# A change to a kernel

A Trainium2 kernel in raw Bass. Each change is traced through the code before it is run; then its result is given, and at the end why.

## The inputs

From the reference program:

~~~python
kernel_name = 'mk_cond_seq_d4_seqx_r8_7ae296'
~~~

The reference program's inputs, by name, type and shape:

~~~text
x: float32 [32, 128, 144]
cond_1152: float32 [32, 144]
L0_cond_g1: float32 [1]
L0_cond_g2: float32 [1]
L0_cond_qkv_w: float32 [432, 144]
L0_cond_qkv_b: float32 [432]
L0_cond_qg: float32 [1]
L0_cond_kg: float32 [1]
L0_cond_proj_w: float32 [144, 144]
L0_cond_proj_b: float32 [144]
L0_cond_fc1_w: float32 [576, 144]
L0_cond_fc1_b: float32 [576]
L0_cond_fc2_w: float32 [144, 576]
L0_cond_fc2_b: float32 [144]
L0_cond_ada_w: float32 [864, 144]
L0_cond_ada_b: float32 [864]
L1_cond_w_qkv: float32 [144, 432]
L1_cond_b_qkv: float32 [432]
L1_cond_w_proj: float32 [144, 144]
L1_cond_b_proj: float32 [144]
L1_cond_w_fc1: float32 [144, 576]
L1_cond_b_fc1: float32 [576]
L1_cond_w_fc2: float32 [576, 144]
L1_cond_b_fc2: float32 [144]
L1_cond_w_ada: float32 [144, 864]
L1_cond_b_ada: float32 [864]
L2_cond_qkv_w: float32 [144, 432]
L2_cond_qkv_b: float32 [432]
L2_cond_out_w: float32 [144, 144]
L2_cond_out_b: float32 [144]
L2_cond_w1: float32 [144, 576]
L2_cond_b1: float32 [576]
L2_cond_w2: float32 [576, 144]
L2_cond_b2: float32 [144]
L2_cond_ada_w: float32 [144, 864]
L2_cond_ada_b: float32 [864]
L3_cond_qkv_w: float32 [144, 432]
L3_cond_qkv_b: float32 [432]
L3_cond_proj_w: float32 [144, 144]
L3_cond_proj_b: float32 [144]
L3_cond_fc1_w: float32 [144, 576]
L3_cond_fc1_b: float32 [576]
L3_cond_fc2_w: float32 [576, 144]
L3_cond_fc2_b: float32 [144]
L3_cond_ada_w: float32 [144, 864]
L3_cond_ada_b: float32 [864]
~~~

## The kernel

This version passes the check below. Parts that the changes do not touch are left out, as marked.

~~~python
from contextlib import ExitStack
import concourse.bass as bass
from concourse import mybir
F32 = mybir.dt.float32
BF16 = mybir.dt.bfloat16
ALU = mybir.AluOpType
ACT = mybir.ActivationFunctionType
AX_X = mybir.AxisListType.X
LAYERS = 4
FLOW = "aaat"
KINDS = "a" * LAYERS
SEQS, TOK, DIM = 32, 128, 144
HEADS = 16
# ... lines 14 to 19 left out
GB = 4
GT = GB * TOK
GROUPS = SEQS // GB
NG = LAYERS * GROUPS
QKM = 96
QKT = 2 * DIM // QKM
# ... lines 26 to 39 left out
CHUNKS = HEADS // CH
STEPS = GB * CHUNKS
# ... lines 42 to 44 left out
def layer_of(g):
    return g // GROUPS
def flow_of(g):
    return FLOW[layer_of(g)]
# ... lines 49 to 62 left out
def uses_of(g):
    J, L = g + 1, g + 2
    early = J < NG and flow_of(J) == "t"
# ... lines 66 to 85 left out
CONSTS = 4 + 1 + QKM // HEADS + 2 + 1 + 1
MASKS = 6 + 4 + 3
PER_GROUP = {
# ... lines 89 to 94 left out
    "qk_done": QKT, "qk_taken": QKT, "qk_high": QKT, "qk_mid": QKT, "qk_low": QKT,
    "v_done": 2, "v_ready": 2,
    "score_done": STEPS, "max_done": STEPS, "max_high": GB, "max_low": GB,
    "mT_done": GB, "mT_copied": GB,
    "st_done": STEPS, "exp_done": STEPS, "pv_done": STEPS,
# ... lines 100 to 104 left out
    "qk_rest": QKT, "qk_sq": QKT, "norm_done": 1, "norm_max": 1, "norm_ln": 1, "norm_exp": 1, "norm_y2": 1, "norm_t": 1,
    "norm_y": 1, "spread_done": QKT, "qk_scaled": QKT,
# ... lines 107 to 125 left out
def blocks_kernel(nc, t, out):
    ctx = ExitStack()
    with ctx:
# ... lines 129 to 158 left out
        part_high = sb("part_high", [QKM, QKT, GT], BF16)
        part_mid = sb("part_mid", [QKM, QKT, GT], BF16)
        part_low = sb("part_low", [QKM, QKT, GT], BF16)
        qk_rest = sb("qk_rest", [QKM, QKT, GT])
# ... lines 163 to 184 left out
        pick = sb("pick", [QKM, QKT, 2 * HEADS])
        spread = sb("spread", [2 * HEADS, 2 * DIM])
        head_gain = sb("head_gain", [2 * HEADS, 1])
        norm_room = sb("norm_room", [128, 2 * HALF_STACK])
        n0 = QKT * GT
        qk_raw = norm_room[0:QKM, 0:n0].rearrange("p (t n) -> p t n", t=QKT)
        norm2 = norm_room[0:2 * HEADS, n0:n0 + GT]
        norm_y = norm_room[0:2 * HEADS, n0 + GT:n0 + 3 * GT].rearrange("p (i n) -> p i n", i=2)
# ... lines 193 to 221 left out
        score_bank = [ps(f"score_bank{i}") for i in range(2)]
        st_bank = [ps(f"st_bank{i}") for i in range(2)]
        o_bank = [ps(f"o_bank{i}") for i in range(2)]
        lin = [ps(f"lin{i}") for i in range(2)]
        mod_banks = (lin, score_bank, st_bank, o_bank)
# ... lines 227 to 235 left out
        def need(eng, name, g, k):
            unit, n = (1, PER_GROUP[name]) if name in PER_GROUP else (16, PER_GROUP_DMA[name])
            if name in TOKEN_ONLY:
                g = g - FIRST_TOKEN_GROUP
            value = unit * (n * g + k + 1)
            if value > 0:
                eng.wait_ge(S[name], value)
# ... lines 243 to 251 left out
        def half_of(g, b, c):
            return c // 2 if flow_of(g) == "a" else b // 2
        def score_columns(s, g, b, c, j, rows):
            at = half_of(g, b, c) * HALF
            room = stack[g % 2][s][at:at + rows, :]
            if flow_of(g) == "a":
# ... lines 258 to 260 left out
        def _(eng):
# ... lines 262 to 279 left out
            def load_gates(g):
                at = first_seq(g)
                for w in range(2):
                    src = gates_dram[layer_of(g), w, at:at + GB].rearrange("b n -> (b n)")
                    eng.dma_start(gates[:, w, :, :].rearrange("p b n -> p (b n)"), src.partition_broadcast(128))\
                       .then_inc(S["gates_loaded"], 16)
            def store_parts(L):
                for i, (part, ready) in enumerate(((part_high, "qk_high"), (part_mid, "qk_mid"),
                                                   (part_low, "qk_low"))):
                    need(eng, ready, L, QKT - 1)
                    if i == 0:
                        need(eng, "stack_loaded", L - 1, STACK_LOADS - 1)
                    for s, T, p0, p1 in ((0, 0, 0, QKM), (0, 1, 0, DIM - QKM), (1, 1, DIM - QKM, QKM), (1, 2, 0, QKM)):
# ... lines 293 to 295 left out
                        r = at[0] * DIM + T * QKM + p0 - s * DIM
# ... lines 297 to 305 left out
            def load_stack(L):
                need(eng, "parts_stored", L, LAST_STORE)
                if flow_of(L) == "a":
                    need(eng, "st_done", L - 2, STEPS - 1)
# ... lines 310 to 329 left out
                    n = i % 2 * TOK
                    eng.dma_start(v_dram[i // 2, :, n:n + TOK, :].rearrange("h t d -> t h d"),
                                  v_tok[:, i, :].rearrange("p (h d) -> p h d", d=HD)).then_inc(S["v_stored"], 16)
                need(eng, "v_stored", J, GB - 1)
                need(eng, "v_mixed", J - 1, 1)
                eng.dma_start(v_mix[:, :, :].rearrange("p (f b) n -> p f (b n)", f=2),
                              v_dram.rearrange("f h t d -> f (h t d)").rearrange("f (r c) -> r f c", r=128))\
                   .then_inc(S["v_loaded"], 16)
            def load_max(g, b):
                need(eng, "mT_copied", g, b)
                if b == 0:
                    need(eng, "stack_loaded", g, STACK_LOADS - 1)
                for f in range(2):
                    at = b // 2 * HALF + f * HEADS
                    row = f * HALF + MAX_ROW
                    eng.dma_start(stack[g % 2][0][row:row + 2, :].rearrange("r (h n) -> r h n", n=GT)
                                  [:, :, b * TOK:(b + 1) * TOK], max_T[at:at + HEADS, b, :]).then_inc(S[f"m_loaded{b}"], 16)
            load_gates(0)
            eng.wait_ge(setup["pads"], 32)
            eng.wait_ge(setup["mods_done"], LAYERS)
            store_parts(0)
            load_stack(0)
            def body(g):
                J, L = g + 1, g + 2
                if g >= 0 and flow_of(g) == "a":
                    load_max(g, 2)
                    load_max(g, 3)
                if J < NG and flow_of(J) == "t":
                    mix_values(J)
                if L < NG:
                    if L == FIRST_TOKEN_GROUP:
                        mask_on(L)
                    store_parts(L)
                    if L == 1:
                        eng.wait_ge(setup["split"], 7 * LAYERS)
                    load_stack(L)
                if J < NG and flow_of(J) == "a":
                    load_max(J, 0)
                    load_max(J, 1)
                if g < 0:
                    return
                need(eng, "x_mlp", g, 1)
                if layer_of(g) == LAYERS - 1:
                    at = first_seq(g)
                    eng.dma_start(out[at:at + GB].rearrange("b t d -> t b d"), x[:, at:at + GB, :])\
                       .then_inc(setup["out"], 16)
                if J < NG:
                    load_gates(J)
            for g in range(-1, NG):
                body(g)
            eng.wait_ge(setup["out"], 16 * GROUPS)
        @block.gpsimd
        def _(eng):
            eng.memset(ident[:, :], 0.0).then_inc(setup["const"], 1)
            eng.memset(pick[:, :, :], 0.0).then_inc(setup["const"], 1)
            eng.memset(spread[:, :], 0.0).then_inc(setup["const"], 1)
            eng.memset(neg_half[:, :], -0.5).then_inc(setup["const"], 1)
            eng.wait_ge(setup["const"], 4)
            eng.affine_select(out=ident[:, :], in_=ident[:, :], compare_op=ALU.not_equal, fill=1.0,
                              base=0, pattern=[[-1, 128]], channel_multiplier=1).then_inc(setup["const"], 1)
            heads = pick[:, :, :].rearrange("p t (s h) -> p t s h", s=2)
            for a in range(QKM // HEADS):
                eng.affine_select(out=heads, in_=heads, compare_op=ALU.not_equal, fill=1.0, base=-a * HEADS,
                                  pattern=[[0, QKT], [0, 2], [-1, HEADS]], channel_multiplier=1)\
                   .then_inc(setup["const"], 1)
                eng.wait_ge(setup["const"], 6 + a)
            eng.affine_select(out=heads[:, :, 0, :], in_=heads[:, :, 0, :], compare_op=ALU.is_ge, fill=0.0,
                              base=DIM - 1, pattern=[[-QKM, QKT], [0, HEADS]], channel_multiplier=-1)\
               .then_inc(setup["const"], 1)
            eng.affine_select(out=heads[:, :, 1, :], in_=heads[:, :, 1, :], compare_op=ALU.is_ge, fill=0.0,
                              base=-DIM, pattern=[[QKM, QKT], [0, HEADS]], channel_multiplier=1)\
               .then_inc(setup["const"], 1)
            rows = spread[:, :].rearrange("m (s d h) -> m s d h", s=2, d=HD)
# ... lines 403 to 411 left out
            for i, first in enumerate((0, HEADS // 2, HALF, HALF + HEADS // 2)):
                eng.affine_select(out=minus, in_=minus, compare_op=ALU.not_equal, fill=-1.0, base=-first,
# ... lines 414 to 424 left out
            def mods_of(g, i):
# ... lines 426 to 429 left out
                eng.tensor_copy(mods[i][:, :, :], mod_main[:, layer_of(g), 2 * i:2 * i + 2, at:at + GB])\
                   .then_inc(S[name], 1)
                eng.tensor_copy(mods_rem[i][:, :, :], mod_rem[:, layer_of(g), 2 * i:2 * i + 2, at:at + GB])\
                   .then_inc(S[name], 1)
            def rstd_of(g, i, h=0):
                piece = Piece(i, h)
                need(eng, ("n1_var", "n2_var")[i], g, piece.var + 2)
                need(eng, ("n1_ready", "n2_ready")[i], g - 1, piece.normed)
                eng.tensor_tensor(rstd[i][:, piece.here], var[i][:, piece.here], neg_half[:, piece.here], ALU.pow)\
                   .then_inc(S[("n1_rstd", "n2_rstd")[i]], 1)
# ... lines 440 to 442 left out
            def lows(L):
                for T in range(QKT):
                    need(eng, "qk_mid", L, T)
                    if T == 0:
                        need(eng, "parts_stored", L - 1, LAST_STORE)
                    eng.tensor_tensor(part_low[:, T, :], qk_rest[:, T, :], part_mid[:, T, :], ALU.subtract)\
                       .then_inc(S["qk_low"], 1)
            def reorder(J):
                need(eng, "stack_loaded", J, STACK_LOADS - 1)
                need(eng, "st_done", J - 2, STEPS - 1)
                for s in range(2):
                    eng.tensor_copy(stack[J % 2][s].rearrange("p (c m) -> p c m", m=TOK),
                                    stage[s].rearrange("p (m c) -> p c m", m=TOK)).then_inc(S["reordered"], 1)
            eng.wait_ge(setup["mods_kept"], 2 * LAYERS + 1)
            mods_of(0, 0)
            rstd_of(0, 0)
            rstd_of(1, 0)
            lows(0)
            def body(g):
                J, L, M = g + 1, g + 2, g + 3
                if L < NG:
                    mods_of(L, 0)
                if g >= 0:
                    mods_of(g, 1)
                if J < NG and flow_of(J) == "t":
                    reorder(J)
                if L < NG and layer_of(L):
                    lows(L)
                if M < NG:
# ... lines 472 to 482 stand in the diff
        @block.scalar
        def _(eng):
            eng.wait_ge(setup["c"], 32)
            eng.activation(c_exp[:, 0, :], cT[:, :], ACT.Exp, scale=-1.0).then_inc(setup["c_exp"], 1)
            eng.activation(c_exp_rem[:, 0, :], cT_rem[0:REM, :], ACT.Exp, scale=-1.0)\
               .then_inc(setup["c_exp"], 1)
            for h in range(4):
                n = SEQS // 4
                eng.dma_start(x[:, h * n:(h + 1) * n, :], t["x"][h * n:(h + 1) * n].rearrange("b t d -> t b d"))\
                   .then_inc(setup["x"], 16)
            eng.dma_start(part_of[:, :], t["part_of"]).then_inc(setup["part_of"], 16)
            eng.wait_ge(setup["stage_clear"], 1 + LAYERS)
            for l in range(LAYERS):
                for r in (0, MID_ROW):
                    src = t[f"h_w{l}"][128:DIM, :].rearrange("(o r) n -> o r n", o=1).broadcast_to([3, REM, W_COLS])
                    eng.dma_start(w_stage[l][r:r + 3 * REM, :], src).then_inc(setup[f"staged{l}"], 16)
                eng.dma_start(w_stage[l][BIAS_ROW:BIAS_ROW + 3, :], t[f"h_w{l}"][DIM, :].partition_broadcast(3))\
                   .then_inc(setup[f"staged{l}"], 16)
                done = setup["weights" if l else "weights_first"]
                eng.dma_start(w_h[l][:, :], t[f"h_w{l}"][0:128, :]).then_inc(done, 16)
                eng.dma_start(w_o[l][:, :], t[f"o_w{l}"][0:128, :]).then_inc(done, 16)
                eng.dma_start(w_o_rem[l][O_ROW:O_ROW + REM + 1, :], t[f"o_w{l}"][128:DIM + 1, :]).then_inc(done, 16)
                eng.dma_start(w_f2[l][:, 0:4, :], t[f"f2_w{l}"][0:512, :].rearrange("(t p) n -> p t n", p=128))\
                   .then_inc(done, 16)
                eng.dma_start(w_f2[l][0:65, 4, :], t[f"f2_w{l}"][512:HIDDEN + 1, :]).then_inc(done, 16)
# ... lines 508 to 515 left out
            def modulated(g, i, h=0):
# ... lines 517 to 525 left out
                flow = "a" if i else flow_of(g)
# ... lines 527 to 538 left out
            def squares(L, T):
                need(eng, "qk_taken", L, T)
                if T == 0:
                    need(eng, "qk_low", L - 1, QKT - 1)
                eng.activation(qk_sq[:, T, :], qk_raw[:, T, :], ACT.Square).then_inc(S["qk_sq"], 1)
            def head_norms(L):
                need(eng, "norm_max", L, 0)
                eng.activation(norm_t[:, 0, :], norm2, ACT.Ln).then_inc(S["norm_ln"], 1)
                need(eng, "norm_ln", L, 0)
                eng.activation(norm_y[:, 0, :], norm_t[:, 0, :], ACT.Exp, scale=-0.5)\
                   .then_inc(S["norm_exp"], 1)
            def high(L, T):
                if T == 0:
                    need(eng, "parts_stored", L - 1, LAST_STORE)
                if layer_of(L) == 0:
                    need(eng, "qk_scaled", L, T)
                    src = qk_raw[:, T, :]
                else:
                    need(eng, "qk_done", L, T)
                    src = score_bank[T % 2][0:QKM, :]
                eng.activation(part_high[:, T, :], src, ACT.Copy).then_inc(S["qk_high"], 1)
            def values(J, h):
                need(eng, "v_done", J, h)
                bank = lin[LIN_BANK[f"V{h}"]][:, 0:2 * DIM]
                if flow_of(J) == "t":
# ... lines 564 to 567 left out
                if h == 0:
                    need(eng, "pv_done", J - 1, STEPS - 1)
# ... lines 570 to 572 left out
            def mixed_values(J):
                need(eng, "v_loaded", J, 0)
                need(eng, "pv_done", J - 1, STEPS - 1)
# ... lines 576 to 579 left out
            def copy_max(g, b):
                need(eng, "mT_done", g, b)
                if g and flow_of(g - 1) == "a":
# ... lines 583 to 608 left out
            for T in range(QKT):
                squares(0, T)
            head_norms(0)
            for T in range(QKT):
                high(0, T)
            def attention(g):
                L = g + 2
                more, normed_heads = L < NG, L < NG and layer_of(L) == 0
                for i in range(STEPS):
                    if g >= 0:
# ... lines 619 to 621 left out
                        else:
                            need(eng, "pv_done", g - 1, i - PBUFS + STEPS)
                        eng.activation(probs[:, i % PBUFS, :], st_bank[i % 2][:, :], ACT.Exp, scale=float(HD) ** -0.5)\
                           .then_inc(S["exp_done"], 1)
# ... lines 626 to 629 left out
                    if i in (3, 4) and g + 1 < NG and flow_of(g + 1) == "t":
                        values(g + 1, i - 3)
                    if i == 5 and g >= 0:
                        copy_max(g, 3)
                    if i in (8, 9, 12) and more:
                        T = (8, 9, 12).index(i)
                        if normed_heads:
                            squares(L, T)
                        else:
                            high(L, T)
                    if i >= 6 and i % 4 == 2 and g >= 0:
                        copy_o(g, (i - 6) // 4)
                    if i >= 10 and i % 4 == 2 and g >= 0:
                        copy_oT(g, (i - 10) // 4)
                if normed_heads:
                    head_norms(L)
                elif g >= 0:
                    first_use("gelu_table", g, GELU[layer_of(g)])
                if g >= 0:
                    copy_o(g, 3)
            def body(g):
                J, L = g + 1, g + 2
                normed_heads = L < NG and layer_of(L) == 0
                late = J < NG and flow_of(J) == "a"
                attention(g)
                if normed_heads and g >= 0:
                    first_use("gelu_table", g, GELU[layer_of(g)])
                if g >= 0:
# ... lines 658 to 672 stand in the diff
                    mixed_values(J)
                for h in range(2 if g >= 0 else 0):
                    half = slice(h * GT // 2, (h + 1) * GT // 2)
                    need(eng, "fc2_done", g - 1, h)
                    for T in range(FCT):
                        need(eng, "fc1_done", g, h * FCT + T)
                        m = FCM[T]
                        eng.activation(gelu[0:m, T, half], lin[LIN_BANK[f"F{h}{T}"]][0:m, 0:GT // 2],
# ... lines 681 to 686 stand in the diff
                    copy_max(J, 0)
                    copy_max(J, 1)
            for g in range(-1, NG):
                body(g)
        @block.vector
        def _(eng):
            eng.memset(stage_room[:, :], 0.0).then_inc(setup["stage_clear"], 1)
            for l in range(LAYERS):
                eng.memset(w_o_rem[l][:, :], 0.0).then_inc(setup["stage_clear"], 1)
            eng.memset(oT_rem[0:O_ROW, :], 0.0).then_inc(setup["ones"], 1)
            for buf in (h1T_rem[0], h1T_rem[1], h2T_rem, oT_rem[O_ROW:128]):
                eng.memset(buf[:, :], 1.0).then_inc(setup["ones"], 1)
            eng.memset(gelu[64:128, FCT - 1, :], 1.0).then_inc(setup["ones"], 1)
            eng.memset(table_use[:, :], 0.0).then_inc(setup["ones"], 1)
            eng.memset(v_aug[:, :, :, :], 1.0).then_inc(setup["ones"], 1)
            eng.wait_ge(setup["c_exp"], 2)
            eng.tensor_scalar(c_exp[:, 1, :], c_exp[:, 0, :], 1.0, None, ALU.add).then_inc(setup["silu"], 1)
            eng.tensor_scalar(c_exp_rem[:, 1, :], c_exp_rem[:, 0, :], 1.0, None, ALU.add).then_inc(setup["silu"], 1)
            eng.memset(silu_rem[:, :], 1.0).then_inc(setup["silu"], 1)
            eng.wait_ge(setup["silu"], 3)
            eng.reciprocal(c_exp[:, 0, :], c_exp[:, 1, :]).then_inc(setup["silu"], 1)
            eng.reciprocal(c_exp_rem[:, 0, :], c_exp_rem[:, 1, :]).then_inc(setup["silu"], 1)
            eng.wait_ge(setup["silu"], 5)
            eng.tensor_tensor(silu[:, :], cT[:, :], c_exp[:, 0, :], ALU.mult).then_inc(setup["silu"], 1)
            eng.tensor_tensor(silu_rem[0:REM, :], cT_rem[0:REM, :], c_exp_rem[:, 0, :], ALU.mult)\
# ... lines 712 to 714 left out
            eng.tensor_scalar(gain[:, :], gain[:, :], float(DIM) ** 0.5, None, ALU.mult).then_inc(setup["picks"], 1)
            eng.tensor_scalar(spread[:, :], spread[:, :], head_gain[:, 0:1], float(HD) ** 0.5, ALU.mult, ALU.mult)\
# ... lines 717 to 721 left out
            def statistics(g, i, h=0):
# ... lines 723 to 735 left out
                if layer_of(g) == 0:
                    eng.tensor_tensor(mean_sq[:, 0, at], moments[i][:, at, 0], moments[i][:, at, 0], ALU.mult)\
# ... lines 738 to 742 left out
                    eng.tensor_scalar(var[i][:, at], mean_sq[:, 1, at], float(DIM), 1e-24, ALU.mult, ALU.max)\
# ... lines 744 to 747 left out
            def normalise(g, i, h=0):
# ... lines 749 to 751 left out
                for b in piece.seqs:
                    if layer_of(g) == 0:
                        ins = eng.tensor_scalar(normed[i][:, b, :], rows_of(g, b), rstd[i][:, b:b + 1], None, ALU.mult)
                    else:
                        ins = eng.tensor_scalar(normed[i][:, b, :], rows_of(g, b), moments[i][:, b, 0:1], rstd[i][:, b:b + 1],
                                                ALU.subtract, ALU.mult)
# ... lines 758 to 763 left out
            def modulated(L):
# ... lines 765 to 769 left out
                for b in range(2, 4):
                    c = (b - 2) * 256
                    eng.tensor_scalar(columns_of(hT_last[0], flow_of(L), b), bank[0:REM_ROWS, c + TOK:c + 2 * TOK]
                                      .rearrange("p (t e) -> p t e", e=BLOCKS),
                                      mods_rem[0][:, 1, b:b + 1], mods_rem[0][:, 0, b:b + 1], ALU.mult, ALU.add)\
                       .then_inc(S["h1_ready_dve"], 1)
                for b in range(2, 4):
                    c = (b - 2) * 256
                    eng.tensor_scalar(columns_of(h1T[L % 2], flow_of(L), b), bank[:, c:c + TOK]
                                      .rearrange("p (t e) -> p t e", e=BLOCKS),
                                      mods[0][:, 1, b:b + 1], mods[0][:, 0, b:b + 1], ALU.mult, ALU.add)\
# ... lines 781 to 808 left out
                                  rem[LOW_ROW:REM_ROWS, tok], ALU.subtract).then_inc(S[done], 1)
            def raw(L, T):
                need(eng, "qk_done", L, T)
                if T == 0:
                    need(eng, "qk_high", L - 1, QKT - 1)
                    need(eng, "qk_rest", L - 1, QKT - 1)
                eng.tensor_copy(qk_raw[:, T, :], score_bank[T % 2][0:QKM, :]).then_inc(S["qk_taken"], 1)
            def head_norms(L):
                need(eng, "norm_done", L, 0)
                need(eng, "norm_y", L - 1, 0)
                eng.tensor_scalar(norm2, score_bank[1][0:2 * HEADS, :], 1e-24, None, ALU.max)\
                   .then_inc(S["norm_max"], 1)
            def newton(L):
                need(eng, "norm_exp", L, 0)
                eng.tensor_tensor(norm_t[:, 1, :], norm_y[:, 0, :], norm_y[:, 0, :], ALU.mult)\
                   .then_inc(S["norm_y2"], 1)
                need(eng, "norm_y2", L, 0)
                eng.scalar_tensor_tensor(out=norm_t[:, 0, :], in0=norm_t[:, 1, :], scalar=-0.5,
                                         in1=norm2, op0=ALU.mult, op1=ALU.mult)\
                   .then_inc(S["norm_t"], 1)
                need(eng, "norm_t", L, 0)
                need(eng, "spread_done", L - 1, QKT - 1)
                eng.scalar_tensor_tensor(out=norm_y[:, 1, :], in0=norm_t[:, 0, :], scalar=1.5,
                                         in1=norm_y[:, 0, :], op0=ALU.add, op1=ALU.mult)\
                   .then_inc(S["norm_y"], 1)
            def fit(L):
# ... lines 835 to 841 stand in the diff
                if T == 0:
                    need(eng, "qk_low", L - 1, QKT - 1)
                if layer_of(L) == 0:
                    eng.tensor_tensor(qk_rest[:, T, :], qk_raw[:, T, :], part_high[:, T, :], ALU.subtract)\
                       .then_inc(S["qk_rest"], 1)
                else:
                    eng.tensor_tensor(qk_rest[:, T, :], score_bank[T % 2][0:QKM, :],
                                      part_high[:, T, :], ALU.subtract).then_inc(S["qk_taken"], 1)
                need(eng, "qk_taken" if layer_of(L) else "qk_rest", L, T)
                if T == 0:
                    need(eng, "parts_stored", L - 1, LAST_STORE)
                eng.tensor_copy(part_mid[:, T, :], qk_rest[:, T, :]).then_inc(S["qk_mid"], 1)
            def mid_or_raw(L, T):
                if layer_of(L) == 0:
                    raw(L, T)
                else:
                    mid(L, T)
            def maximum(g, i):
                b, c = divmod(i, CHUNKS)
                need(eng, "score_done", g, i)
                if c == 0:
                    need(eng, "max_low", g - 1, b)
                eng.tensor_reduce(maxima[:, b, CH * c:CH * c + CH],
                                  score_bank[i % 2][:, :].rearrange("p (h k) -> p h k", h=CH), AX_X, ALU.max)\
                   .then_inc(S["max_done"], 1)
            def split_max(g, b):
# ... lines 868 to 875 left out
            def divide(g, b):
# ... lines 877 to 884 left out
                eng.tensor_tensor(o_tok[:, b % 2, :].rearrange("p (h d) -> p h d", d=HD), o[:, :, 0:HD],
                                  o_recip[:, b % 2, :].rearrange("p (h r) -> p h r", r=1)
                                  .broadcast_to([128, HEADS, HD]), ALU.mult).then_inc(S["o_normed"], 1)
            def residual(g, h, which):
# ... lines 889 to 899 left out
                eng.tensor_tensor(gated[:, h, :], lin[LIN_BANK[f"{use}{h}"]][:, 0:2 * DIM],
                                  gates[:, which, 2 * h:2 * h + 2, :].rearrange("p b n -> p (b n)"), ALU.mult)\
# ... lines 902 to 909 left out
            for l in range(LAYERS):
# ... lines 911 to 916 left out
                eng.tensor_scalar(w_h_rem[l][:, :], w_parts[:, 0, :], part_of[:, 0:1], None, ALU.mult)\
# ... lines 918 to 922 left out
                eng.scalar_tensor_tensor(out=w_h_rem[l][:, :], in0=w_parts[:, 1, :], scalar=part_of[:, 1:2],
                                         in1=w_h_rem[l][:, :], op0=ALU.mult, op1=ALU.add)\
                   .then_inc(setup["split"], 1)
                eng.wait_ge(setup["split"], 7 * l + 6)
                eng.scalar_tensor_tensor(out=w_h_rem[l][:, :], in0=w_rest, scalar=part_of[:, 2:3],
                                         in1=w_h_rem[l][:, :], op0=ALU.mult, op1=ALU.add)\
                   .then_inc(setup["split"], 1)
                eng.wait_ge(setup["mods_done"], l + 1)
                for main, n, bank in ((mod_main, 128, mod_banks[l][0][:, 0:128]),
# ... lines 932 to 937 left out
                    else:
                        eng.tensor_scalar(d[:, 0, 1, :], v[:, 0, 1, :], 1.0, gain[0:n, 0:1], ALU.add, ALU.mult)
                        ins = eng.tensor_scalar(d[:, 1, 1, :], v[:, 1, 1, :], 1.0, gain[0:n, 1:2], ALU.add, ALU.mult)
# ... lines 941 to 950 left out
            for T in range(QKT):
# ... lines 952 to 954 left out
            fit(0)
            for T in range(QKT):
                mid(0, T)
            def body(g):
                J, L, M = g + 1, g + 2, g + 3
                normed_heads = L < NG and layer_of(L) == 0
                if g >= 0:
                    for i in range(AHEAD, STEPS):
# ... lines 963 to 967 left out
                if L < NG:
                    last_parts(L, 0)
                if g >= 0:
                    divide(g, 0)
                if L < NG:
                    mid_or_raw(L, 0)
                    mid_or_raw(L, 1)
                if g >= 0:
                    divide(g, 1)
                if L < NG:
                    mid_or_raw(L, 2)
                if M < NG:
                    statistics(M, 0)
                if normed_heads:
                    head_norms(L)
                if g >= 0:
                    divide(g, 2)
                if M < NG and not normed_heads:
                    normalise(M, 0)
                if normed_heads:
                    newton(L)
                if g >= 0:
                    residual(g, 0, 0)
                    divide(g, 3)
                    statistics(g, 1, 0)
# ... lines 993 to 998 stand in the diff
                if g >= 0:
                    residual(g, 1, 0)
                    last_parts(g, 1, 0)
                    statistics(g, 1, 1)
                if J < NG:
                    maximum(J, 0)
                if g >= 0:
                    normalise(g, 1, 1)
                if J < NG:
# ... lines 1008 to 1019 stand in the diff
                body(g)
        @block.tensor
        def _(eng):
            def bank_of(use, g):
                before = USE_BEFORE[use, g]
                if before is not None:
                    _, name, k = LIN_USES[before[0]]
                    need(eng, name, before[1], k)
                return lin[LIN_BANK[use]]
            eng.wait_ge(setup["silu"], 7)
            for l in range(LAYERS):
                eng.wait_ge(setup[f"ada{l}"], 32)
                shifts, rows = mod_banks[l]
                for j, k in enumerate((0, 1, 3, 4)):
                    for m, c0, c1 in ((128, 0, k * DIM), (REM, 128, k * DIM + 128)):
                        o = shifts[0:m, c0 + j * SEQS:c0 + (j + 1) * SEQS]
                        eng.matmul(o, w_ada[l][:, c1:c1 + m], silu[:, :], start=True, stop=False)
                        eng.matmul(o, w_ada_rem[l][:, c1:c1 + m], silu_rem[:, :], start=False, stop=True)
                for w in range(2):
                    o = rows[0:SEQS, w * DIM:(w + 1) * DIM]
                    c1 = (2 + 3 * w) * DIM
                    eng.matmul(o, silu[:, :], w_ada[l][:, c1:c1 + DIM], start=True, stop=False)
                    ins = eng.matmul(o, silu_rem[:, :], w_ada_rem[l][:, c1:c1 + DIM], start=False, stop=True)
                ins.then_inc(setup["mods_done"], 1)
            eng.wait_ge(setup["mods_kept"], 2 * LAYERS)
            eng.matmul(lin[0][0:REM_ROWS, :], copier[:, :], mod_last[:, :, :, :].rearrange("p l i b -> p (l i b)"),
                       start=True, stop=True).then_inc(setup["mods_done"], 1)
            def flip_rows(g, i, h):
                use = ("T1_", "T2_")[i] + str(h)
                need(eng, ("n1_ready", "n2_ready")[i], g, Piece(i, 0 if i == 0 else h).ready)
                bank = bank_of(use, g)
                for b in (0, 1):
                    src = normed[i][:, 2 * h + b, :]
                    eng.transpose(bank[:, b * 256:b * 256 + TOK], src[:, 0:128], ident[:, :])
                    ins = eng.transpose(bank[0:REM_ROWS, b * 256 + TOK:(b + 1) * 256],
                                        normed_last[i][:, 2 * h + b, :], ident[:, :])
                ins.then_inc(S[("t1_done", "t2_done")[i]], 1)
            def queries_keys(L, T, long=True, short=True):
                bank = score_bank[T % 2][0:QKM, :]
                l = layer_of(L)
                cols = slice(W_QK + T * QKM, W_QK + (T + 1) * QKM)
                if long:
                    if T == 0:
                        need(eng, "h1_ready_act", L, 3)
                        need(eng, "h1_ready_dve", L, 3)
# ... lines 1065 to 1071 stand in the diff
                if short:
                    if T == 0:
                        need(eng, "h1_parts", L, 3)
                    eng.matmul(bank, w_h_rem[l][:, cols], h1T_rem[L % 2][:, :], start=False, stop=True)\
                       .then_inc(S["qk_done"], 1)
            def head_norms(L):
                need(eng, "qk_taken", L, 1)
                for T in range(QKT):
                    need(eng, "qk_sq", L, T)
                    ins = eng.matmul(score_bank[1][0:2 * HEADS, :], pick[:, T, :], qk_sq[:, T, :], start=T == 0,
                                     stop=T == QKT - 1)
                ins.then_inc(S["norm_done"], 1)
# ... lines 1084 to 1094 stand in the diff
                l = layer_of(J)
                for b in range(2):
                    tok = slice((2 * h + b) * TOK, (2 * h + b + 1) * TOK)
                    o = bank[:, b * DIM:(b + 1) * DIM]
                    cols = slice(W_V, W_V + DIM)
                    eng.matmul(o, h1T[J % 2][:, tok], w_h[l][:, cols], start=True, stop=False)
                    ins = eng.matmul(o, h1T_rem[J % 2][:, tok], w_h_rem[l][:, cols], start=False, stop=True)
                ins.then_inc(S["v_done"], 1)
            def scores(g, i):
                b, c = divmod(i, CHUNKS)
                if i == 0 and flow_of(g) == "a":
                    need(eng, "stack_loaded", g, STACK_LOADS - 1)
                elif i == 0:
                    need(eng, "reordered", g, 1)
# ... lines 1109 to 1116 stand in the diff
                    ins = eng.matmul(score_bank[i % 2][:, j * TOK:(j + 1) * TOK],
                                     score_columns(0, g, b, c, j, MAX_ROW), score_columns(1, g, b, c, j, MAX_ROW),
                                     start=True, stop=True)
                ins.then_inc(S["score_done"], 1)
            def flip_max(g, b):
                need(eng, "max_low", g, b)
                bank_of(f"mT{b}", g)
                n = b // 2 * HALF + 2 * HEADS
                eng.transpose(lin_b[LIN_BANK[f"mT{b}"]][0:n, 0:TOK], max_parts[:, b, 0:n], ident_b[:, :])\
                   .then_inc(S["mT_done"], 1)
            def shifted_scores(g, i):
                b, c = divmod(i, CHUNKS)
                if c == 0 and flow_of(g) == "a":
                    need(eng, f"m_loaded{b}", g, 1)
                elif c == 0:
                    need(eng, "mT_copied", g, b)
                if i >= 2:
# ... lines 1134 to 1139 stand in the diff
                                     start=True, stop=flow_of(g) == "a")
                    if flow_of(g) == "t":
                        e, at = CH * c + j, half_of(g, b, c) * HALF
                        ins = eng.matmul(o, minus_row[at:at + HALF, e:e + 1].broadcast_to([HALF, TOK]),
                                         max_T[at:at + HALF, b, :], start=False, stop=True)
                ins.then_inc(S["st_done"], 1)
            def weighted_values(g, i):
                b, c = divmod(i, CHUNKS)
                need(eng, "exp_done", g, i)
                if c == 0:
                    need(eng, "v_ready" if flow_of(g) == "a" else "v_mixed", g, b // 2)
                    if b >= 2:
                        need(eng, "o_normed", g, b - 2)
                    else:
                        need(eng, "o_normed", g - 1, b + 2)
                for j in range(CH):
                    ins = eng.matmul(o_bank[b % 2][32 * j:32 * j + 32, c * TOK:(c + 1) * TOK],
                                     v_aug[:, b, CH * c + j, :], probs[:, i % PBUFS, j * TOK:(j + 1) * TOK],
                                     start=True, stop=True)
                ins.then_inc(S["pv_done"], 1)
            def o_to_tokens(g, b):
                need(eng, "o_copied", g, b)
                for c in range(CHUNKS):
                    ins = eng.transpose(o_bank[b % 2][:, c * TOK:(c + 1) * TOK],
                                        o_feat[:, b % 2, c * TOK:(c + 1) * TOK], ident[:, :])
                ins.then_inc(S["o_tok_done"], 1)
# ... lines 1166 to 1172 left out
            def project(g, h):
                need(eng, "oT_ready", g, 2 * h + 1)
                bank = bank_of(f"PJ{h}", g)
                l = layer_of(g)
# ... lines 1177 to 1182 left out
            def up(g, h):
# ... lines 1184 to 1187 left out
                l = layer_of(g)
# ... lines 1189 to 1200 left out
            def down(g, b):
# ... lines 1202 to 1204 left out
                l = layer_of(g)
# ... lines 1206 to 1224 left out
            for T in range(QKT):
                queries_keys(0, T)
            head_norms(0)
            spread_norms(0)
            def attention(g):
                L = g + 2
                more = L < NG
                for i in range(STEPS + LAG):
                    if i < STEPS and g >= 0:
                        shifted_scores(g, i)
                        if i + AHEAD < STEPS:
# ... lines 1236 to 1244 left out
                    if i in (3, 4) and g + 1 < NG and flow_of(g + 1) == "t":
                        values(g + 1, i - 3)
                    if i == 5 and g >= 0:
                        flip_max(g, 3)
                    if more:
                        if i in (5, 6):
                            queries_keys(L, i - 5, short=False)
                        if i == 8:
                            queries_keys(L, 0, long=False)
                            queries_keys(L, 1, long=False)
                        if i == 11:
                            queries_keys(L, 2)
                        if i == 13 and layer_of(L) == 0:
                            head_norms(L)
                    if g >= 0:
                        if i in (8, 12, 16):
                            o_to_tokens(g, i // 4 - 2)
                        if i in (10, 14):
                            flip_o(g, (i - 10) // 4)
                        if i == 16:
                            project(g, 0)
            def body(g):
                J, L = g + 1, g + 2
                late = J < NG and flow_of(J) == "a"
                attention(g)
# ... lines 1270 to 1276 stand in the diff
                if g >= 0:
                    flip_o(g, 3)
                    project(g, 1)
                    flip_rows(g, 1, 0)
                if late:
                    values(J, 1)
                ahead = iter(range(AHEAD))
                def some_scores(n):
                    if J < NG:
                        for _ in range(n):
                            scores(J, next(ahead))
                if g < 0:
                    some_scores(AHEAD)
                    flip_max(J, 0)
                    flip_max(J, 1)
                    return
                some_scores(2)
# ... lines 1294 to 1299 stand in the diff
                some_scores(1)
                for T in up(g, 1):
                    some_scores(1)
                down(g, 2)
                some_scores(1)
                if J < NG:
                    flip_max(J, 0)
                down(g, 3)
                some_scores(2)
                if J < NG:
                    flip_max(J, 1)
            for g in range(-1, NG):
                if g == 0:
                    eng.wait_ge(setup["weights"], 16 * 5 * (LAYERS - 1))
                    eng.wait_ge(setup["split"], 7 * LAYERS)
                body(g)
def kernel(**inputs):
    import numpy as np
    import concourse.bacc as bacc
    from concourse.bass_utils import run_bass_kernel_spmd
    names = {
        0: ("qkv_w", "qkv_b", "proj_w", "proj_b", "fc1_w", "fc1_b", "fc2_w", "fc2_b", "ada_w", "ada_b"),
        1: ("w_qkv", "b_qkv", "w_proj", "b_proj", "w_fc1", "b_fc1", "w_fc2", "b_fc2", "w_ada", "b_ada"),
        2: ("qkv_w", "qkv_b", "out_w", "out_b", "w1", "b1", "w2", "b2", "ada_w", "ada_b"),
        3: ("qkv_w", "qkv_b", "proj_w", "proj_b", "fc1_w", "fc1_b", "fc2_w", "fc2_b", "ada_w", "ada_b"),
    }
# ... lines 1326 to 1356 left out
~~~

## The check

Each version is built for the chip and then run in the instruction-level simulator with its race detector on. The run must end, and the outputs must be finite and agree with the reference within bounds. A version can fail by a data race, a semaphore race, a deadlock, NaN or inf, wrong values, a read of memory that it has not written, or a refusal by the build. The simulator fills memory that was never written with NaN and refuses most reads of bytes that still belong to an earlier tile.

## Change 1, to the kernel above

~~~diff
--- before.py
+++ after.py
@@ -472,11 +472,15 @@
                     rstd_of(M, 0)
                 if g >= 0:
                     rstd_of(g, 1, 0)
-                if L < NG and not layer_of(L):
+                if g >= 0:
+                    rstd_of(g, 1, 1)
+                if L < NG and not layer_of(L) and g < 0:
                     lows(L)
                 if g >= 0:
-                    rstd_of(g, 1, 1)
                     add_mlp(g, 0)
+                if L < NG and not layer_of(L) and g >= 0:
+                    lows(L)
+                if g >= 0:
                     add_mlp(g, 1)
             for g in range(-1, NG):
                 body(g)
@@ -658,15 +662,12 @@
                     copy_oT(g, 2)
                 if late:
                     values(J, 0)
-                if normed_heads:
-                    high(L, 0)
-                    high(L, 1)
                 if g >= 0:
                     copy_oT(g, 3)
-                if normed_heads:
-                    high(L, 2)
-                if g >= 0:
                     modulated(g, 1, 0)
+                else:
+                    for T in range(QKT):
+                        high(L, T)
                 if late:
                     values(J, 1)
                 if J < NG and not late:
@@ -681,6 +682,9 @@
                                        GELU[layer_of(g)]).then_inc(S["gelu_ready"], 1)
                     if h == 0:
                         modulated(g, 1, 1)
+                    if h == 1 and normed_heads:
+                        for T in range(QKT):
+                            high(L, T)
                 if g >= 0:
                     first_use("exp_table", g, ACT.Exp)
                 if J < NG:
@@ -835,7 +839,7 @@
                 for T in range(QKT):
                     need(eng, "spread_done", L, T)
                     need(eng, "qk_sq", L, T)
-                    eng.tensor_tensor(qk_raw[:, T, :], qk_raw[:, T, :], score_bank[T % 2][0:QKM, :], ALU.mult)\
+                    eng.tensor_tensor(qk_raw[:, T, :], qk_raw[:, T, :], st_bank[T % 2][0:QKM, :], ALU.mult)\
                        .then_inc(S["qk_scaled"], 1)
             def mid(L, T):
                 need(eng, "qk_high", L, T)
@@ -993,6 +997,7 @@
                     normalise(g, 1, 0)
                 if normed_heads:
                     normalise(M, 0)
+                if normed_heads and g < 0:
                     fit(L)
                     for T in range(QKT):
                         mid(L, T)
@@ -1008,12 +1013,18 @@
                     maximum(J, 1)
                 if g >= 0:
                     last_parts(g, 1, 1)
+                if g >= 0 and normed_heads:
+                    fit(L)
+                if g >= 0:
                     residual(g, 0, 1)
                 if J < NG:
                     for i in range(2, AHEAD):
                         maximum(J, i)
                         if i % CHUNKS == CHUNKS - 1:
                             split_max(J, i // CHUNKS)
+                    if g >= 0 and normed_heads and i == 8:
+                        for T in range(QKT):
+                            mid(L, T)
                 if g >= 0:
                     residual(g, 1, 1)
             for g in range(-1, NG):
@@ -1065,7 +1076,7 @@
                     if T < 2:
                         need(eng, "max_done", L - 2, STEPS - 2 + T)
                         if L == 1:
-                            need(eng, "qk_scaled", 0, QKT - 1)
+                            need(eng, ("qk_taken", "norm_max")[T], 0, (QKT - 1, 0)[T])
                     else:
                         need(eng, "qk_taken", L, 0)
                     eng.matmul(bank, w_h[l][:, cols], h1T[L % 2][:, :], start=True, stop=False)
@@ -1084,11 +1095,13 @@
             def spread_norms(L):
                 need(eng, "norm_y", L, 0)
                 for T in range(QKT):
-                    if T == 0:
-                        need(eng, "qk_taken", L, 2)
+                    if T < 2 <= L:
+                        need(eng, "exp_done", L - 2, STEPS - 2 + T)
+                    if T < 2 and L == 1:
+                        need(eng, "qk_scaled", 0, (2, 1)[T])
                     if T == 2:
                         need(eng, "qk_scaled", L, 0)
-                    eng.matmul(score_bank[T % 2][0:QKM, :], spread[:, T * QKM:(T + 1) * QKM], norm_y[:, 1, :],
+                    eng.matmul(st_bank[T % 2][0:QKM, :], spread[:, T * QKM:(T + 1) * QKM], norm_y[:, 1, :],
                                start=True, stop=True).then_inc(S["spread_done"], 1)
             def values(J, h):
                 bank = bank_of(f"V{h}", J)
@@ -1109,8 +1122,10 @@
                 if i >= 2:
                     need(eng, "max_done", g, i - 2)
                 elif g + 1 < NG:
-                    name = "qk_taken" if layer_of(g + 1) else "qk_scaled"
-                    need(eng, name, g + 1, (2, 1)[i])
+                    if i == 1 and layer_of(g + 1) == 0:
+                        need(eng, "norm_max", g + 1, 0)
+                    else:
+                        need(eng, "qk_taken", g + 1, (2, 1)[i])
                 else:
                     need(eng, "max_done", g - 1, i - 2 + STEPS)
                 for j in range(CH):
@@ -1134,6 +1149,8 @@
                     need(eng, "exp_done", g, i - 2)
                 else:
                     need(eng, "exp_done", g - 1, i - 2 + STEPS)
+                    if g + 1 < NG and layer_of(g + 1) == 0:
+                        need(eng, "qk_scaled", g + 1, (2, 1)[i])
                 for j in range(CH):
                     o = st_bank[i % 2][:, j * TOK:(j + 1) * TOK]
                     ins = eng.matmul(o, score_columns(1, g, b, c, j, HALF), score_columns(0, g, b, c, j, HALF),
@@ -1270,7 +1287,7 @@
                 if g >= 0:
                     flip_o(g, 2)
                     o_to_tokens(g, 3)
-                if L < NG and layer_of(L) == 0:
+                if g < 0:
                     spread_norms(L)
                 if late:
                     values(J, 0)
@@ -1294,6 +1311,8 @@
                 for T in up(g, 0):
                     pass
                 flip_rows(g, 1, 1)
+                if L < NG and layer_of(L) == 0:
+                    spread_norms(L)
                 down(g, 0)
                 some_scores(1)
                 down(g, 1)
~~~

### Trace

1. Hunks in order.
 - gpsimd body: `rstd_of(g, 1, 1)` moves ahead of `lows(L)`. For layer 0 with g >= 0, `lows(L)` now sits between `add_mlp(g, 0)` and `add_mlp(g, 1)`. Touches `part_low`, `qk_low`.
 - scalar body: `high(L, T)` stays at the old place only for g = -1. For g >= 0 it runs after the h == 1 gelus. Touches `part_high`, `qk_high`.
 - vector `fit`: reads `st_bank[T % 2]` instead of `score_bank[T % 2]`.
 - vector body: `fit` and `mid` stay at the old place only for g < 0. For g >= 0, `fit(L)` follows `last_parts(g, 1, 1)` and `mid` is placed near `maximum(J, i)` under `i == 8`. Touches `qk_rest`, `part_mid`, `qk_mid`.
 - tensor: `queries_keys`, `scores` and `shifted_scores` get new waits. `spread_norms` writes `st_bank` and, for g >= 0, runs after `flip_rows(g, 1, 1)`.

2. Constants. SEQS 32 and GB 4 give GROUPS = 8 and NG = 32. QKT = 288/96 = 3. The four 128-token columns of a bank give CH = 4, CHUNKS = 4, STEPS = 16. Layer 0 is groups 0..7, so `normed_heads` holds for L = 1..7, which is g = -1..5.

3. Are the score banks free when `scores(J, 0)` and `scores(J, 1)` start? Bank 0 last carries T = 2, read by `raw(L, 2)`, and `need qk_taken g+1, 2` covers it. Bank 1 last carries the norm sums, read by DVE `tensor_scalar(norm2, score_bank[1]...)`, and `norm_max` covers it. For L = 1 in `queries_keys`, the pair `qk_taken 0,2` and `norm_max 0,0` covers the same two readers of group 0. Closed.

4. Are the st banks free for `spread_norms(L)`? For L = 2, T = 0 waits for `exp_done(0, 14)` = 15 and T = 1 for `exp_done(0, 15)` = 16, the last ACT reads of each bank. T = 2 waits for `qk_scaled(L, 0)`. L = 1 waits for `qk_scaled(0, 2)` and `(0, 1)`. In the other direction, `shifted_scores(g, 0/1)` waits for `qk_scaled(g+1, 2)` and `(g+1, 1)`. The Trainium skill's PSUM page asks for exactly this ordering by bank and quadrant. For L = 0, st_bank is also a `mod_banks` entry. PE waits `mods_kept` >= 2 * LAYERS first; the lines that raise it are left out. Nothing printed opens this.

5. Does g = -1 run? PE: `spread_norms(1)`, then `values(0, 0)`. ACT: `values(0, 0)`, then `high(1, 0..2)`. DVE: `fit(1)`, then `mid(1, 0..2)`. gpsimd: `lows(1)`. `fit` T = 0 releases spread T = 2, and `high` waits for `qk_scaled`. No cycle. After this, groups 0 and 1 have been counted: `qk_mid` = 6, `qk_rest` = 6, `qk_low` = 6.

6. g = 0, L = 2: does `fit(2)` meet its producers? PE reaches `spread_norms(2)` after `flip_rows(0, 1, 1)`, whose normalised rows come from DVE `normalise(g, 1, 1)`, before `fit`. `residual(g, 0, 1)` follows `fit`, and `down(g, 0)` follows the spread. The order is consistent. ACT `high(2, T)` then waits for `qk_scaled(2, T)` and `parts_stored(1)`, both reachable.

7. Now `mid(2, T)` for g = 0. The added lines stand at this depth:
 `for i in range(2, AHEAD):` at 20 columns
 `maximum(J, i)` at 24 columns
 `if g >= 0 and normed_heads and i == 8:` at 20 columns.
 The `if` is therefore a sibling of the `for`, not part of its body. It is tested once, after the loop, with i = AHEAD - 1. Is AHEAD 9, which would make the test true?

8. AHEAD's definition is left out, but printed lines bound it. On PE, `if i + AHEAD < STEPS` issues the remaining scores during attention, so score 15 would go out at i = 15 - AHEAD. At `i == 5`, `flip_max(g, 3)` waits for `max_low(g, 3)`, which needs the maxima of scores 12..15. PE could not pass that wait unless score 15 were issued by i = 5, so AHEAD >= 10.

9. A second count comes from `some_scores` in body(g >= 0): 2 before `up(g, 0)`, 1 after `down(g, 0)`, 1 after `down(g, 1)`, one per trip of `up(g, 1)`, 1 after `down(g, 2)`, 2 after `down(g, 3)`. FCT is 5: `w_f2` has tiles 0..3 plus tile 4, and `gelu[64:128, FCT - 1]` holds its ones row. With one yield per tile the total is 2 + 1 + 1 + 5 + 1 + 2 = 12. `next(ahead)` on an exhausted iterator would raise, so AHEAD = 12 fits and 9 does not. After the loop i = 11, and `i == 8` is false.

10. Consequence: for g = 0..5 no `mid(L, T)` is emitted. The old call is now guarded by `g < 0`, and `mid_or_raw` calls `raw` for layer 0. Groups 2..7 have no producer of `qk_rest`, `part_mid`, `qk_mid`.

11. Who waits? gpsimd in body(0), after `add_mlp(0, 0)`, runs `lows(2)`: `need qk_mid, 2, 0` is 3*2 + 0 + 1 = 7, while `qk_mid` stands at 6. The next possible increment is `mid(8, ...)` in DVE body(6). DVE reaches body(1) at best, where `raw(3, 0)` needs `qk_rest(2, 2)` = 9 with 6 present. DVE cannot reach body(6).

12. The others follow. `add_mlp(0, 1)` is behind `lows(2)` on the gpsimd queue. Sync `store_parts(2)` needs `qk_low(2, 2)` = 9 with 6 present, so `load_max(1, 0)` behind it is never issued. PE then stops at `shifted_scores(1, 0)` on `m_loaded0`. No engine can raise `qk_mid`.

13. Could something else fail first? Missing writes to `part_mid` would show stale data only through the store. That store waits part by part: `qk_high(2)` can pass and the high part may be sent, but the mid part needs `qk_mid(2, 2)` = 9 and is never sent. Nothing reads the incomplete stack. The new bank accesses of steps 3 and 4 are ordered.

14. Weighing: the bank move and its waits hold up on the printed lines. The certain fault, on every schedule, is the `i == 8` test standing outside its loop, which drops `mid` for groups 2..7. The forecast is a hang, first at gpsimd's wait for `qk_mid` >= 7 in body(0), with sync, DVE and PE stopping behind it. The remaining doubt is the hidden value of AHEAD, which two separate counts put above 9.

Verdict before the run: it deadlocks (chance of passing: 5 in 100).

### Result

The version deadlocked.

~~~text
DeadlockException: Deadlock detected!
simulate(): machine quiescent with 5 timeline(s) still parked — deadlock:
  Core 0: SP waits for DVE, DVE waits for PE, PE waits for SP.
  Core 0: SP is stuck at I-138 (DMACopy, kernel.py:305): qk_mid (Sem122) is 6 and must be >= 9. DVE I-8797 (TensorCopy, kernel.py:857) would add 1, but comes 712 instructions after I-7612, where DVE is stuck; 71 more instructions would add to it.
  Core 0: DVE is stuck at I-7612 (EventSemaphore, just before kernel.py:868): score_done (Sem126) is 28 and must be >= 29. PE I-14622 (Matmult, kernel.py:1132) would add 1, but comes 8 instructions after I-14613, where PE is stuck; 483 more instructions would add to it.
  Core 0: PE is stuck at I-14613 (EventSemaphore, just before kernel.py:1156): m_loaded0 (Sem166) is 32 and must be >= 64. SP I-155 (DMACopy, kernel.py:345) would add 16, but comes 14 instructions after I-138, where SP is stuck; 45 more instructions would add to it.
  Core 0: PL is stuck at I-1397 (EventSemaphore, just before kernel.py:448): qk_mid (Sem122) is 6 and must be >= 7. DVE I-8797 (TensorCopy, kernel.py:857) would add 1, but comes 712 instructions after I-7612, where DVE is stuck; 71 more instructions would add to it.
  Core 0: ACT is stuck at I-2526 (EventSemaphore, just before kernel.py:628): st_done (Sem132) is 16 and must be >= 17. PE I-14617 (Matmult, kernel.py:1156) would add 1, but comes 4 instructions after I-14613, where PE is stuck; 495 more instructions would add to it.
~~~

## Trying a fix

Steps 7 to 12 already found this fault: `qk_mid` (Sem122) is 6, GpSimd needs 7 and SP needs 9, and the next `part_mid` copy, DVE I-8797, is 712 instructions ahead. The `i == 8` block must be inside the maxima loop.

~~~diff
--- before.py
+++ after.py
@@ -1023,7 +1023,7 @@
                         if i % CHUNKS == CHUNKS - 1:
                             split_max(J, i // CHUNKS)
-                    if g >= 0 and normed_heads and i == 8:
-                        for T in range(QKT):
-                            mid(L, T)
+                        if g >= 0 and normed_heads and i == 8:
+                            for T in range(QKT):
+                                mid(L, T)
                 if g >= 0:
                     residual(g, 1, 1)
~~~

Groups 2 to 7 regain their three `mid` calls. At `i == 8` DVE has finished maxima 0 to 8, so the scores issued within `up(g, 1)` can proceed, the gelus finish and `high` releases `mid`. The new risk is a cycle through left-out bank waits of `up` or `down`, or a race in the moved bank traffic that the hang hid. The printed waits show neither, so a pass is likely. Chance of passing: 88 in 100.

The patched version passed the check.

The patched version passed; it was not run on a chip. The run confirms that the feared cycle or race does not appear in the simulator. The patch cures the fault and gives up nothing of the change. "The `i == 8` block must be inside the maxima loop" is too strong: by the printed order, the three `mid` calls could likely also stand after that loop with the `i == 8` test dropped. That placement was not run.

## Why change 1 failed

The rule comes from the code: a wait needs increments that the engines which make them can reach, so each group that `lows` and `store_parts` wait for needs its own `mid` calls. Before the change, `fit(L)` and the three `mid` calls stood under `if normed_heads:` with no test on a loop variable, so each such group got them. A chip would hang too; the Trainium skill's page on debugging hangs names unsatisfiable semaphore waits as a cause.

The trace in hindsight. The forecast was right. Step 7 decided it by reading the depth of the `i == 8` test, and step 10 drew the consequence. AHEAD's definition is left out. Steps 8 and 9 inferred it from waits and call counts, resting on the unprinted bodies of `split_max` and `up`; `score_done` 28 = 16 + 12 settles it at 12. The 7 of step 11, the 9 of step 13 and the stop on `m_loaded0` in step 12 match the message. Step 11 places DVE in body(1) "at best"; the stop at score 29 is there, at `maximum(1, 12)`, ahead of `raw(3, 0)`. The store's stop on `qk_mid` bears out step 13. The bank moves of steps 3 and 4 are kept in the patched version, which passed.

To carry over. When work is moved beside a Python loop under a test on the loop variable, check whether the test is inside the loop, and count the emitted increments per group against the waits that need them.
